# A change to a kernel

A Trainium2 kernel in raw Bass. Each change is traced through the code before it is run; then its result is given, and at the end why.

## The inputs

From the reference program:

~~~python
kernel_name = 'mk_flamingo_gated_d1_seqx_r8_4a3878'
~~~

The reference program's inputs, by name, type and shape:

~~~text
x: float32 [16, 128, 128]
ctx_1024: float32 [16, 128, 128]
g_xattn: float32 [1]
g_ffn: float32 [1]
L0_xattn_Wq: float32 [128, 128]
L0_xattn_bq: float32 [128]
L0_xattn_Wk: float32 [128, 128]
L0_xattn_bk: float32 [128]
L0_xattn_Wv: float32 [128, 128]
L0_xattn_bv: float32 [128]
L0_xattn_Wo: float32 [128, 128]
L0_xattn_bo: float32 [128]
L0_ffn_gate_w: float32 [128, 8]
L0_ffn_gate_b: float32 [8]
L0_ffn_w1: float32 [8, 128, 512]
L0_ffn_b1: float32 [8, 512]
L0_ffn_w2: float32 [8, 512, 128]
L0_ffn_b2: float32 [8, 128]
~~~

## The kernel

This version passes the check below. Parts that the changes do not touch are left out, as marked.

~~~python
import numpy as np
import concourse.bass as bass
from concourse import mybir
from contextlib import ExitStack
SEQS, QLEN, D = 16, 128, 128
HEADS, HD = 16, 8
EXPERTS, HID = 8, 512
TOKENS = SEQS * QLEN
P = 128
CHUNK = 4
CT = CHUNK * QLEN
CHUNKS = SEQS // CHUNK
PAIRS = HEADS // 2
TERMS = 6
SLOTS = 8
HALVES = 2
ROWS = 64
RING = 2
NPART = 3
VW = HD + 1
VZ = 2 * VW
HC = HID // P
CAP = TOKENS + P
TILES = TOKENS // P + EXPERTS - 1
XW = D + EXPERTS
RW = 144
SCALE_AT, SHIFT_AT, TOKEN_AT = XW, XW + 1, XW + 2
WROW = HID + HC * D + HC
WARM = 10
EPS = 1e-5
EXP_LEAST = -87.33654475
GROUP = CHUNK
GROUPS = SEQS // GROUP
EARLY = -(-((SEQS - GROUP) * QLEN - EXPERTS * (P - 1)) // P)
LATE = TILES - EARLY
FIRST_PACK = (("wk", D), ("bk", 1), ("wq", D), ("bq", 1), ("ident", P), ("bv", 1))
VALUE_PACK = (("wv", D),)
LATE_PACK = (("wo", D), ("wog", EXPERTS), ("gate_w", EXPERTS), ("centre", P), ("wo_rows", D), ("bo_col", 1),
             ("expert_no", EXPERTS), ("region", EXPERTS), ("upto", EXPERTS * EXPERTS), ("tiles_no", TILES),
             ("token_no", SEQS), ("row_no", 1), ("spare", RW))
HALF_PACK = (("identb", P), ("before", P))
ROW_PACK = (("bo", D), ("bog", EXPERTS), ("gate_b", EXPERTS), ("gates", 2))
TERM_PARTS = {"q": (0, 1, 2, 0, 1, 0), "k": (0, 0, 0, 1, 1, 2)}
def build(nc, io):
    fp32, bf16 = mybir.dt.float32, mybir.dt.bfloat16
    i32, u32 = mybir.dt.int32, mybir.dt.uint32
    ALU, ACT, AX = mybir.AluOpType, mybir.ActivationFunctionType, mybir.AxisListType
    ds = bass.ds
    rows_dram = nc.dram_tensor("rows_dram", [EXPERTS * CAP + P, RW], fp32, kind="Internal").ap()
    with ExitStack() as ctx:
        def sb(name, shape, dt=fp32):
            return ctx.enter_context(nc.sbuf_tensor(name, shape, dt))
        def sem(name):
            return ctx.enter_context(nc.semaphore(name))
# ... lines 55 to 57 left out
        def field(pack, fields, name, width=None):
            at = 0
            for n, w in fields:
                if n == name:
                    return packs[pack][:, at:at + (width or w)]
                at += w
# ... lines 64 to 69 left out
        identb, before = (field("half", HALF_PACK, n) for n, _ in HALF_PACK)
# ... lines 71 to 102 left out
        logit, top, shifted, escore, hit = (sb(n, E3) for n in ("logit", "top", "shifted", "escore", "hit"))
# ... lines 104 to 113 left out
        tile_e, tile_r, tile_at, tile_end = (sb(n, [P, LATE]) for n in ("tile_e", "tile_r", "tile_at", "tile_end"))
# ... lines 115 to 117 left out
        first_at = sb("first_at", [P, 1])
        tab = sb("tab", [1, 2 * TILES], i32)
        R, LOADS, FETCH = 6, 12, 4
        FLYING, HELD = 2, 3
# ... lines 122 to 124 left out
        def take(n, place_):
            used[place_] += n
            assert used[place_] <= spaces[place_].shape[-1]
            return spaces[place_][:, used[place_] - n:used[place_]]
# ... lines 129 to 135 left out
        pairs = [ctx.enter_context(nc.psum_tensor(f"pair{i}", [P, 2 * CT], fp32)) for i in range(3)]
        act_bank, dve_bank = (ctx.enter_context(nc.psum_tensor(f"bank{i}", [P, CT], fp32)) for i in (6, 7))
        bank = [pair[:, k * CT:(k + 1) * CT] for pair in pairs for k in range(2)]
# ... lines 139 to 144 left out
        gate_x = dve_bank[:, 392:392 + CHUNK * EXPERTS]
        ranks = dve_bank[:, 424:424 + (GROUP + 1) * EXPERTS].rearrange("p (t e) -> p t e", e=EXPERTS)
        s_first, s_wv, s_row, s_half, s_late, s_b2 = (
            sem(f"{n}_loaded") for n in ("first_pack", "value_pack", "row_pack", "half_pack", "late_pack", "b2_rows"))
# ... lines 149 to 163 left out
        s_pool, s_chain = sem("pool_own_order"), sem("dve_own_order")
        s_s1, s_mx, s_nm, s_mt, s_mtc = (sem(n) for n in (
            "score_halves_ready", "maxima_halves_taken", "max_split", "max_transposed", "max_copied"))
        s_mrow = [sem(f"max_rows_stored_{u}") for u in range(4)]
        s_s2, s_exp, s_pv, s_ot, s_ott = (sem(n) for n in (
            "shifted_halves_ready", "probs_halves_ready", "pv_done", "pv_evacuated", "pv_transposed"))
        s_rs, s_norm, s_ht, s_htc, s_wo, s_x1 = (sem(n) for n in (
            "sums_inverted", "heads_normalised", "heads_transposed", "headsT_ready", "output_projected", "x1_ready"))
        s_st2, s_ag2, s_veps2, s_rstd2 = (sem(n) for n in ("x1_stats_ready", "x1_moments_ready", "x1_veps_ready", "x1_rstd_ready"))
        s_shift, s_gexp, s_oh, s_rank, s_routed = (sem(n) for n in (
            "gate_logits_shifted", "gate_exp_ready", "choice_ready", "ranks_ready", "row_places_ready"))
        s_scat, s_scat_last = [sem(f"first_rows_scattered_{u}") for u in range(FLYING)], sem("last_rows_scattered")
        s_base = sem("next_group_bases_ready")
        s_token = sem("tokens_found")
        s_again = sem("rows_read_again_marked")
        s_taba, s_tabb = sem("early_table_ready"), sem("late_table_ready")
        s_tile = [sem(f"tile_loaded_{u}") for u in range(LOADS)]
        s_out = [sem(f"results_stored_{u}") for u in range(FLYING)]
        s_xb2_early = sem("early_rows_with_b2_ready")
        s_wexp, s_b2g, s_w1 = sem("expert_weights_loaded"), sem("b2_gated"), sem("w1_in_place")
        s_z, s_tt, s_ttc, s_up, s_ra, s_rv, s_down, s_xb2, s_res = (sem(n) for n in (
            "rows_scaled", "rows_transposed", "rowsT_ready", "hidden_ready", "relu_by_act", "relu_by_dve",
            "expert_out_ready", "rows_with_b2_ready", "result_ready"))
        class Order:
            def __init__(self, eng, s):
                self.eng, self.sem, self.n, self.at = eng, s, 0, {}
            def after(self, ins):
                self.mark(ins, None)
                self.eng.wait_ge(self.sem, self.n)
            def mark(self, ins, what):
                self.n += 1
                ins.then_inc(self.sem, 1)
                self.at[what] = self.n
            def need(self, what):
                self.eng.wait_ge(self.sem, self.at[what])
        def wait(eng, s, value):
            if value > 0:
                eng.wait_ge(s, value)
        def chunk(c):
            return slice(c * CHUNK, (c + 1) * CHUNK)
        def tok(u):
            return slice(u * QLEN, (u + 1) * QLEN)
        def seq_of(n):
            return n // CHUNK, tok(n % CHUNK)
        ALL_STACK = 16 * TERMS
        LAG_MT, LAG_S2, LAG_PV, LAG_HT = 1, 3, 4, 5
        ACT_ROWS = 2
        FRONT_K, FRONT_Q, FRONT_G = {2: 2, 6: 3}, {3: 2, 7: 3}, {4: 2, 8: 3}
        ROUTE, PLACE = {9: 0, 13: 1}, {11: 0, 15: 1}
        def items(n):
            return [n - lag if 0 <= n - lag < SEQS else None for lag in (0, LAG_MT, LAG_S2, LAG_PV, LAG_HT)]
        def pair_uses():
            for n in range(SEQS):
                q, _, s, _, _ = items(n)
                for t in range(HALVES):
                    if s is not None:
                        yield "shifted", s, t
                    if q is not None:
                        yield "score", q, t
                if n in FRONT_K:
                    yield "k", FRONT_K[n], 0
                if n in FRONT_Q:
                    yield "q", FRONT_Q[n], 0
        uses = list(pair_uses())
        home = {use: k % 3 for k, use in enumerate(uses)}
        ahead = {use: uses[k - 3] if k >= 3 else ("start", k, 0) for k, use in enumerate(uses)}
        for k, s in enumerate(range(SEQS - LAG_S2, SEQS)):
            for t, last in enumerate((("score", SEQS - 1, 0), ("shifted", SEQS - LAG_S2 - 1, 1))):
                home["shifted", s, t] = home[last]
                ahead["shifted", s, t] = ("shifted", s - 1, t) if k else last
        spare_pair = home["score", SEQS - 1, 1]
        assert sorted({home["shifted", SEQS - 1, 0], home["shifted", SEQS - 1, 1], spare_pair}) == [0, 1, 2]
        late_turned, late_projected = bank[2 * spare_pair], bank[2 * spare_pair + 1][:, 0:XW]
        late_sums = bank[2 * home["shifted", SEQS - 1, 0]][:, 0:HALVES * P].rearrange("p (t q) -> p t q", t=HALVES)
        late_ranks = bank[2 * home["shifted", SEQS - 1, 0] + 1][:, 0:(GROUP + 1) * EXPERTS].rearrange("p (t e) -> p t e", e=EXPERTS)
        last_turned = bank[2 * home["shifted", SEQS - 1, 1]][:, 0:HALVES * P]
        last_projected = bank[2 * home["shifted", SEQS - 1, 1] + 1][:, 0:XW]
        last_heads = bank[2 * home["shifted", SEQS - 1, 0]][:, 0:P]
        late_heads, late_max = late_turned[:, 0:P], late_turned[0:4 * PAIRS, P:P + P // 2].bitcast(bf16)
        def front_bank(n, c):
            if c < 2:
                return bank[{"k": (0, 3), "q": (2, 5)}[n][c]]
            return bank[2 * home[n, c, 0]]
        def turned_bank(c):
            return bank[(1, 4)[c]] if c < 2 else bank[2 * home["k", c, 0] + 1]
        def value_bank(c):
            return bank[6] if c < 2 else bank[2 * home["q", c, 0] + 1]
        def group(g):
            return slice(g * GROUP, (g + 1) * GROUP)
        def out_place(t):
            return bank[5 + (t - EARLY + 1) % 2][:, 0:D]
        block = ctx.enter_context(nc.Block())
        @block.sync
        def _(sp):
            def load_x(c):
                sp.dma_start(x[:, chunk(c), 0:D], io["x"][:, chunk(c), :]).then_inc(s_xin[c], 16)
            def load_ctx(c):
                sp.dma_start(ctxT[:, c * CT:(c + 1) * CT], io["ctxT"][:, c * CT:(c + 1) * CT]).then_inc(s_cin[c], 16)
            def slots(c):
                zeros = io["zeros"].to_broadcast([2 * HD, PAIRS * CT])
                for n, slot, source in (("k", 6, io["minus"]), ("k", 7, zeros), ("q", 6, zeros), ("q", 7, zeros)):
                    sp.dma_start(stack[n][slot:P:SLOTS, c].rearrange("r g t -> r (g t)"), source).then_inc(s_slots[c], 16)
            def fill(n, c, k):
                if k == 0:
                    sp.wait_ge(s_high[n], c + 1)
                elif k == 1 and c == 0:
                    sp.wait_ge(s_mid[n], 1)
                else:
                    sp.wait_ge(s_low[n], c + 1)
                for s in range(TERMS):
                    if TERM_PARTS[n][s] == k:
                        sp.dma_start(stack[n][s:P:SLOTS, c], part[n][c % RING][:, k, :]).then_inc(s_stack[n][c], 16)
            def fill_lower(n, c):
                fill(n, c, 1)
                fill(n, c, 2)
# ... lines 279 to 292 left out
            def padding():
                sp.dma_start(b2g[:, :, :].rearrange("p e d -> p (e d)"), io["b2"].to_broadcast([P, EXPERTS * D])).then_inc(s_b2, 16)
                sp.wait_ge(s_late, 16)
                fronts = rows_dram[0:EXPERTS * CAP, :].rearrange("(e r) w -> r e w", r=CAP)[0:P]
                sp.dma_start(fronts, spare.unsqueeze(1).to_broadcast([P, EXPERTS, RW])).then_inc(s_spare, 16)
                sp.dma_start(rows_dram[EXPERTS * CAP:EXPERTS * CAP + P, :], spare).then_inc(s_spare, 16)
# ... lines 299 to 310 left out
            def first_row(t):
                return sp.value_load(tab[0:1, TILES + t:TILES + t + 1], min_val=0, max_val=EXPERTS * CAP)
            def load_tile(t, first):
                wait(sp, s_z, t - FETCH + 1)
                sp.dma_start(rows[t], rows_dram[ds(first, P), :]).then_inc(s_tile[t % LOADS], 16)
            sp.wait_ge(s_taba, 1)
            for u in range(FLYING):
                sp.wait_ge(s_scat[u], 16 * len(range(u, SEQS - GROUP, FLYING)))
            for t in range(EARLY):
                load_tile(t, first_row(t))
            sp.wait_ge(s_tabb, 1)
            held = [first_row(t) for t in range(EARLY, EARLY + HELD)]
            sp.wait_ge(s_spare, 32)
            sp.wait_ge(s_scat_last, 16 * GROUP)
            for t in range(EARLY, TILES):
                load_tile(t, held[t - EARLY] if t < EARLY + HELD else first_row(t))
# ... lines 327 to 329 left out
        def _(pool):
            order = Order(pool, s_pool)
            G = nc.gpsimd
# ... lines 333 to 337 left out
            def powers(c):
                pool.wait_ge(s_veps, c + 1)
                G.tensor_tensor(rstd[:, chunk(c)], veps[:, chunk(c)], power[:, chunk(c)], ALU.pow).then_inc(s_rstd, 1)
                pool.wait_ge(s_rstd, c + 1)
                order.after(G.tensor_tensor(shift[:, chunk(c)], mv[:, chunk(c), 0], rstd[:, chunk(c)], ALU.mult))
                order.after(G.tensor_scalar(shift[:, chunk(c)], shift[:, chunk(c)], -1.0, 0.0, ALU.mult, ALU.add))
                G.tensor_tensor(std[:, chunk(c)], veps[:, chunk(c)], rstd[:, chunk(c)], ALU.mult).then_inc(s_shift1, 1)
            def normalise(c):
                wait(pool, s_xt, c - RING + 1)
                for b in range(CHUNK):
                    at = c * CHUNK + b
                    ins = G.tensor_scalar(xn[c % RING][:, b, :], x[:, at, 0:D], rstd[:, at:at + 1], shift[:, at:at + 1],
                                          ALU.mult, ALU.add)
                ins.then_inc(s_xn["pool"], 1)
            def lower_parts(n, c):
                pool.wait_ge(s_rest[n], c + 1)
                if c >= RING:
                    pool.wait_ge(s_stack[n][c - RING], ALL_STACK)
                order.after(G.tensor_copy(part[n][c % RING][:, 1, :], rest[n][c % RING][:, :]))
                G.tensor_tensor(part[n][c % RING][:, 2, :], rest[n][c % RING][:, :], part[n][c % RING][:, 1, :], ALU.subtract)\
                 .then_inc(s_low[n], 1)
            def add_bias(c):
                if c == 0:
                    pool.wait_ge(s_gates, 1)
                    pool.wait_ge(s_wog, 1)
                    order.after(G.tensor_tensor(box, box, gates[:, 0:1].to_broadcast([P, XW]), ALU.mult))
                pool.wait_ge(s_xg, c + 1)
                G.tensor_tensor(x[:, chunk(c), :], x[:, chunk(c), :], box.unsqueeze(1).to_broadcast([P, CHUNK, XW]), ALU.add)\
                 .then_inc(s_xb, 1)
            def powers2(g):
                pool.wait_ge(s_veps2, g + 1)
                G.tensor_tensor(rstd2[:, group(g)], veps2[:, group(g)], power[:, group(g)], ALU.pow).then_inc(s_rstd2, 1)
            def scatter(seqs):
                for t in seqs:
                    pool.wait_ge(s_routed, t // GROUP + 1)
                    if t < SEQS - 2 * GROUP:
                        wait(pool, s_scat[t % FLYING], 16 * (t // FLYING))
                    pool.indirect_dma_start(rows_dram, bass.IndirectOffsetOnAxis(ap=rowpos[:, t:t + 1], axis=0),
                                            routed[:, t, :], None).then_inc(s_scat[t % FLYING] if t < SEQS - GROUP else s_scat_last, 16)
            def split_max(n):
                pool.wait_ge(s_mx, HALVES * (n + 1))
                wait(pool, s_mt, n - 1)
                order.after(G.tensor_copy(nmax[n % 2][:, :, 0, :], smax[n % 2][:, :, :]))
                G.tensor_tensor(nmax[n % 2][:, :, 1, :], smax[n % 2][:, :, :], nmax[n % 2][:, :, 0, :], ALU.subtract)\
                 .then_inc(s_nm, 1)
            def gate_b2():
                pool.wait_ge(s_b2, 16)
                G.tensor_scalar(b2g[:, :, :].rearrange("p e d -> p (e d)"), b2g[:, :, :].rearrange("p e d -> p (e d)"),
                                gates[:, 1:2], 0.0, ALU.mult, ALU.add).then_inc(s_b2g, 1)
            powers(0)
            powers(1)
# ... lines 389 to 432 left out
            def find_tokens(t):
                if t == EARLY:
                    pool.wait_ge(s_again, 1)
                pool.wait_ge(s_tile[t % LOADS], 16 * (t // LOADS + 1))
                G.tensor_tensor(token[:, t:t + 1], rows[t][:, TOKEN_AT:TOKEN_AT + 1].bitcast(i32), again[:, t:t + 1], ALU.add)\
                 .then_inc(s_token, 1)
            def add_b2(t):
                e = pool.value_load(tab[0:1, t:t + 1], min_val=0, max_val=EXPERTS - 1)
                pool.wait_ge(s_tile[t % LOADS], 16 * (t // LOADS + 1))
                G.tensor_tensor(result[t], rows[t][:, 0:D], b2g[:, ds(e, 1), :].rearrange("p a d -> p (a d)"), ALU.add)                 .then_inc(s_xb2_early, 1)
            pool.wait_ge(s_taba, 1)
            pool.wait_ge(s_b2g, 1)
            for t in range(EARLY):
# ... lines 446 to 456 left out
        def _(act):
            A = nc.scalar.activation
# ... lines 459 to 467 left out
            def high(n, c):
                act.wait_ge(s_proj[n], c + 1)
                if c >= RING:
                    act.wait_ge(s_stack[n][c - RING], ALL_STACK)
                A(part[n][c % RING][:, 0, :], front_bank(n, c), ACT.Identity, bias=bk if n == "k" else bq)\
                    .then_inc(s_high[n], 1)
            def middle(n):
                act.wait_ge(s_rest[n], 1)
                A(part[n][0][:, 1, :], rest[n][0][:, :], ACT.Copy).then_inc(s_mid[n], 1)
            def turn_out(c):
                act.wait_ge(s_xt, c + 1)
                wait(act, s_xg, c - RING + 1)
                A(xnT[c % RING][:, :], turned_bank(c), ACT.Copy).then_inc(s_xtc, 1)
            def values(c):
                act.wait_ge(s_v, c + 1)
                for r in range(2):
                    at = r * (VZ + VW)
                    ins = A(vall[:, chunk(c), :, at:at + HD].rearrange("p b j d -> p (b j) d"),
                            value_bank(c).rearrange("p (m r d) -> p m r d", r=2, d=HD)[:, :, r, :], ACT.Copy)
                ins.then_inc(s_vc, 1)
# ... lines 488 to 507 left out
            def exponent(s, t):
                if t == 0:
                    wait(act, s_pv, s - 1)
                act.wait_ge(s_s2, HALVES * s + t + 1)
                A(probs[s % 2][:, t].rearrange("p h g q -> p (h g q)"), pairs[home["shifted", s, t]][:, :], ACT.Exp,
                  scale=HD ** -0.5).then_inc(s_exp, 1)
            def gate_exp(g):
                act.wait_ge(s_shift, g + 1)
                A(escore[:, group(g), :], shifted[:, group(g), :], ACT.Exp).then_inc(s_gexp, 1)
            def copy_max(m, turned=max_turned):
                wait(act, s_mrow[m % 4], 16 * (m // 4))
                if m >= 2:
                    act.wait_ge(s_mrow[(m - 2) % 4], 16 * ((m - 2) // 4 + 1))
                A(nmaxT[m % 2][:, :], turned, ACT.Copy).then_inc(s_mtc, 1)
            def copy_sums(v, out=pv_out):
                wait(act, s_ott, v - 1)
                A(oT[v % 2][:, :, :], out, ACT.Copy).then_inc(s_ot, 1)
            def copy_heads(h, turned=heads_turned):
                wait(act, s_wo, h)
                A(headsT[:, :], turned, ACT.Identity, bias=bv).then_inc(s_htc, 1)
            for n in range(SEQS):
# ... lines 529 to 547 left out
                if n - 1 in ROUTE:
                    gate_exp(ROUTE[n - 1])
                if s is not None:
                    exponent(s, 1)
# ... lines 552 to 572 left out
            exponent(15, 1)
            gate_exp(2)
            act.wait_ge(s_pv, 15)
            copy_sums(14)
# ... lines 577 to 584 left out
            def copy_w1(t):
                e = act.value_load(tab[0:1, t:t + 1], min_val=0, max_val=EXPERTS - 1)
                A(w1cur[t % R], wexp[:, ds(e, 1), HC * D:WROW].rearrange("p a w -> p (a w)"), ACT.Copy).then_inc(s_w1, 1)
            def scale_rows(t):
                act.wait_ge(s_tile[t % LOADS], 16 * (t // LOADS + 1))
                wait(act, s_tt, t - R + 1)
                A(scaled[t % R], rows[t][:, 0:D], ACT.Identity, bias=rows[t][:, SHIFT_AT:SHIFT_AT + 1],
                  scale=rows[t][:, SCALE_AT:SCALE_AT + 1]).then_inc(s_z, 1)
            def turn_rows(t):
                act.wait_ge(s_tt, t + 1)
                wait(act, s_up, t - R + 1)
                A(rowsT[t % R], bank[0][:, 0:P], ACT.Copy).then_inc(s_ttc, 1)
            def relu(t):
                act.wait_ge(s_up, t + 1)
                wait(act, s_down, t - R + 1)
                for c in range(HC if t < EARLY else HC - 1):
                    ins = A(hidT[t % R][:, c, :], bank[1 + t % 2][:, c * P:(c + 1) * P], ACT.Relu,
                            bias=w1cur[t % R][:, HID + c:HID + c + 1])
                ins.then_inc(s_ra, 1)
            act.wait_ge(s_taba, 1)
            act.wait_ge(s_wexp, 16 * EXPERTS)
            for t in range(EARLY):
                copy_w1(t)
                if t == 2:
                    gate_exp(GROUPS - 1)
            scale_rows(0)
            for t in range(TILES + 1):
                if t + 1 < TILES and t + 1 != EARLY:
                    scale_rows(t + 1)
                if t < TILES:
                    turn_rows(t)
                if t > 0:
                    relu(t - 1)
                if t + 1 == EARLY:
                    scale_rows(t + 1)
        @block.vector
        def _(dve):
            order = Order(dve, s_chain)
            V = nc.vector
            V.memset(onesb[:, :], 1.0).then_inc(s_ones, 1)
            V.memset(qst[:, 0].rearrange("p g t -> p (g t)").bitcast(fp32), 0.0).then_inc(s_clear["q"], 1)
            for g in range(GROUPS):
                V.memset(chosenb[g][:, GROUP, :], 0.0)
            V.memset(done[:, EXPERTS:EXPERTS + 1], 0.0)
            V.memset(again[:, 0:EARLY], 0)
            V.memset(limit[:, EXPERTS:EXPERTS + 1], float(EXPERTS * CAP + P))
            V.memset(routed[:, :, SCALE_AT:RW], 0.0)
            def first_stats(c):
                dve.wait_ge(s_xin[c], 16)
                for b in range(c * CHUNK, (c + 1) * CHUNK):
                    ins = V.bn_stats(stats[:, b, :], x[:, b, 0:D])
                order.after(ins)
                for b in range(c * CHUNK, (c + 1) * CHUNK):
                    ins = V.bn_aggr(mv[:, b, :], stats[:, b, :])
                order.after(ins)
                V.tensor_scalar(veps[:, chunk(c)], mv[:, chunk(c), 1], EPS, None, ALU.add).then_inc(s_veps, 1)
            def take_rest(n, c):
                dve.wait_ge(s_high[n], c + 1)
                wait(dve, s_low[n], c - RING + 1)
                V.scalar_tensor_tensor(out=rest[n][c % RING][:, :], in0=front_bank(n, c), scalar=bk if n == "k" else bq,
                                       in1=part[n][c % RING][:, 0, :], op0=ALU.add, op1=ALU.subtract).then_inc(s_rest[n], 1)
            def low_part(n):
                dve.wait_ge(s_mid[n], 1)
                V.tensor_tensor(part[n][0][:, 2, :], rest[n][0][:, :], part[n][0][:, 1, :], ALU.subtract).then_inc(s_low[n], 1)
            def x_gate(c, where):
                V.tensor_tensor(x[:, chunk(c), D:XW], where.rearrange("p (t e) -> p t e", e=EXPERTS),
                                std[:, chunk(c)].unsqueeze(2).to_broadcast([P, CHUNK, EXPERTS]), ALU.mult).then_inc(s_xg, 1)
# ... lines 652 to 669 left out
            def first_gates():
                dve.wait_ge(s_gox, 1)
                V.tensor_copy(wog, bank[7][:, 8:16])
                dve.wait_ge(s_row, 16)
                V.tensor_copy(bog, bank[7][:, 16:24]).then_inc(s_wog, 1)
                dve.wait_ge(s_shift1, 2)
                x_gate(0, bank[7][:, 64:96])
                x_gate(1, bank[7][:, 96:128])
                dve.wait_ge(s_gates, 1)
            def by_head(out):
                return out.rearrange("p (j w) -> p j w", w=32)[:, :, 0:VZ].rearrange("p j (r d) -> p j r d", r=2)
            def maxima(q, t):
                if t == 0:
                    wait(dve, s_nm, q - 1)
                dve.wait_ge(s_s1, HALVES * q + t + 1)
                V.reduce_max(smax[q % 2][:, :, CHUNK * t:CHUNK * (t + 1)],
                             pairs[home["score", q, t]][:, :].rearrange("p (h g k) -> p h g k", h=2, g=CHUNK), axis=AX.X)\
                    .then_inc(s_mx, 1)
            def moments(j):
                dve.wait_ge(s_x1, j + 1)
                V.bn_stats(stats2[:, j, :], routed[:, j, 0:D]).then_inc(s_st2, 1)
            def gather_moments(j):
                dve.wait_ge(s_st2, j + 1)
                V.bn_aggr(mv2[:, j, :], stats2[:, j, :]).then_inc(s_ag2, 1)
            def second_veps(g):
                dve.wait_ge(s_ag2, GROUP * (g + 1))
                V.tensor_scalar(veps2[:, group(g)], mv2[:, group(g), 1], EPS, None, ALU.add).then_inc(s_veps2, 1)
            GE = [P, GROUP, EXPERTS]
            def wide(a):
                return a.unsqueeze(2).to_broadcast(GE)
            def all_rows(a):
                return a.unsqueeze(1).to_broadcast(GE)
            def scale_logits(g):
                dve.wait_ge(s_rstd2, g + 1)
                of = group(g)
                order.mark(V.tensor_tensor(logit[:, of, :], routed[:, of, D:XW], wide(rstd2[:, of]), ALU.mult), "logit")
            def bias_logits(g):
                of = group(g)
                order.need("logit")
                order.mark(V.tensor_tensor(logit[:, of, :], logit[:, of, :], all_rows(gate_b), ALU.add), "logit")
            def sort_logits(g):
                order.need("logit")
                for t in range(g * GROUP, (g + 1) * GROUP):
                    ins = V.max(top[:, t, :], logit[:, t, :])
                order.mark(ins, "top")
            def shift_logits(g):
                of = group(g)
                order.need("top")
                V.tensor_tensor(shifted[:, of, :], top[:, of, :], top[:, of, 0:1].to_broadcast(GE), ALU.subtract)\
                 .then_inc(s_shift, 1)
            def find_experts(g):
                order.need("top")
                for t in range(g * GROUP, (g + 1) * GROUP):
                    ins = V.max_index(found[:, t, :], top[:, t, :], logit[:, t, :])
                order.mark(ins, "found")
            def how_far_apart(g):
                of = group(g)
                order.need("found")
                order.mark(V.tensor_tensor(apart[:, of], found[:, of, 1], found[:, of, 0], ALU.subtract), "apart")
            def take_lead(g):
                of = group(g)
                dve.wait_ge(s_shift, g + 1)
                order.need("apart")
                order.mark(V.scalar_tensor_tensor(out=lead[:, of], in0=shifted[:, of, 1], scalar=EXP_LEAST, in1=apart[:, of],
                                                  op0=ALU.is_gt, op1=ALU.mult), "lead")
            def pick_later(g):
                of = group(g)
                order.need("lead")
                order.mark(V.scalar_tensor_tensor(out=pickno[:, of], in0=lead[:, of], scalar=0.0, in1=found[:, of, 0],
                                                  op0=ALU.max, op1=ALU.add), "pick")
            def mark_choice(g):
                order.need("pick")
                V.tensor_tensor(chosenb[g][:, 0:GROUP, :], all_rows(expert_no), wide(pickno[:, group(g)]), ALU.is_equal)\
                 .then_inc(s_oh, 1)
            def sum_scores(g):
                of = group(g)
                dve.wait_ge(s_gexp, g + 1)
                V.reduce_sum(esum[:, of], escore[:, of, :], axis=AX.X)
                V.scalar_tensor_tensor(out=w_a[:, of], in0=lead[:, of], scalar=0.0, in1=escore[:, of, 1],
                                       op0=ALU.is_gt, op1=ALU.mult)
                order.mark(V.scalar_tensor_tensor(out=w_b[:, of], in0=lead[:, of], scalar=0.0, in1=escore[:, of, 0],
                                                  op0=ALU.is_le, op1=ALU.mult), "sums")
            def invert_sums(g):
                of = group(g)
                order.need("sums")
                V.reciprocal(erec[:, of], esum[:, of])
                order.mark(V.tensor_tensor(weight[:, of], w_a[:, of], w_b[:, of], ALU.add), "weight")
            def weigh_rows(g):
                of = group(g)
                order.need("weight")
                order.mark(V.tensor_tensor(weight[:, of], weight[:, of], erec[:, of], ALU.mult), "weight")
            def scale_rows(g):
                of = group(g)
                order.need("weight")
                order.mark(V.tensor_tensor(routed[:, of, SCALE_AT], weight[:, of], rstd2[:, of], ALU.mult), "scale")
            def shift_rows(g):
                of = group(g)
                order.need("scale")
                V.scalar_tensor_tensor(out=routed[:, of, SHIFT_AT], in0=mv2[:, of, 0], scalar=-1.0, in1=routed[:, of, SCALE_AT],
                                       op0=ALU.mult, op1=ALU.mult)
            def base(g):
                return region if g == 0 else bases[:, g, :] if g < GROUPS else limit[:, 0:EXPERTS]
            def add_bases(g, ranks=ranks):
                of = group(g)
                order.mark(V.tensor_tensor(hit[:, of, :], ranks[:, 0:GROUP, :], all_rows(base(g)), ALU.add), "hit")
                V.tensor_tensor(base(g + 1), ranks[:, GROUP, :], base(g), ALU.add).then_inc(s_base, 1)
            def keep_chosen(g):
                of = group(g)
                order.need("hit")
                order.mark(V.tensor_tensor(hit[:, of, :], hit[:, of, :], chosenb[g][:, 0:GROUP, :], ALU.mult), "hit")
            def sum_places(g):
                of = group(g)
                order.need("hit")
                order.mark(V.reduce_sum(place[:, of], hit[:, of, :], axis=AX.X), "place")
            def round_places(g):
                of = group(g)
                order.need("place")
                V.tensor_copy(rowpos[:, of], place[:, of]).then_inc(s_routed, 1)
            E88 = [P, EXPERTS, EXPERTS]
            def find_ends(tiles, of_each):
                shape = [P, tiles, EXPERTS]
                order.after(V.tensor_tensor(tab8[:, :, :], upto, of_each.unsqueeze(1).to_broadcast(E88), ALU.mult))
                order.after(V.reduce_sum(ends[:, :], tab8[:, :, :], axis=AX.X))
                order.after(V.tensor_tensor(past[:, 0:tiles, :], ends[:, :].unsqueeze(1).to_broadcast(shape),
                                            tiles_no[:, 0:tiles].unsqueeze(2).to_broadcast(shape), ALU.is_le))
                order.after(V.reduce_sum(tile_e[:, 0:tiles], past[:, 0:tiles, :], axis=AX.X))
            def sum_steps(tiles):
                shape = [P, tiles, EXPERTS]
                V.tensor_tensor(past_limit[:, :, :], past[:, :, :], limit_step[:, :].unsqueeze(1).to_broadcast(shape), ALU.mult)
                order.after(V.tensor_tensor(past[:, 0:tiles, :], past[:, 0:tiles, :],
                                            adjust[:, :].unsqueeze(1).to_broadcast(shape), ALU.mult))
                order.after(V.reduce_sum(tile_r[:, 0:tiles], past[:, 0:tiles, :], axis=AX.X))
            E5 = [P, EARLY, EXPERTS]
            early_past_ends = past[:, 0:EARLY, :]
            def count_early():
                dve.wait_ge(s_base, GROUPS - 1)
                order.mark(V.tensor_tensor(count_i[:, :], base(GROUPS - 1), region, ALU.subtract), "count")
            def whole_tiles():
                order.need("count")
                order.mark(V.tensor_scalar(count_i[:, :], count_i[:, :], 7, None, ALU.arith_shift_right), "count")
            def keep_whole():
                order.need("count")
                order.mark(V.tensor_copy(full[:, :], count_i[:, :]), "full")
            def strip_by_whole():
                order.need("full")
                order.mark(V.tensor_scalar(adjust[:, :], full[:, :], -float(P), float(CAP), ALU.mult, ALU.add), "adjust")
            def whole_up_to():
                order.mark(V.tensor_tensor(tab8[:, :, :], upto, full[:, :].unsqueeze(1).to_broadcast(E88), ALU.mult), "tab8")
            def early_ends():
                order.need("tab8")
                order.mark(V.reduce_sum(ends[:, :], tab8[:, :, :], axis=AX.X), "ends")
            def early_past():
                order.need("ends")
                order.mark(V.tensor_tensor(early_past_ends, ends[:, :].unsqueeze(1).to_broadcast(E5),
                                           tiles_no[:, 0:EARLY].unsqueeze(2).to_broadcast(E5), ALU.is_le), "past")
            def early_expert():
                order.need("past")
                order.mark(V.reduce_sum(tile_e[:, 0:EARLY], early_past_ends, axis=AX.X), "early_expert")
            def early_steps():
                order.need("early_expert")
                order.mark(V.tensor_tensor(early_past_ends, early_past_ends, adjust[:, :].unsqueeze(1).to_broadcast(E5), ALU.mult),
                           "steps")
            def early_experts_out():
                V.tensor_scalar(tab[:, 0:EARLY], tile_e[0:1, 0:EARLY], float(EXPERTS - 1), None, ALU.min)
            def early_rows():
                order.need("steps")
                order.mark(V.reduce_sum(tile_r[:, 0:EARLY], early_past_ends, axis=AX.X), "early_rows")
            def early_starts():
                order.mark(V.tensor_scalar(tile_at[:, 0:EARLY], tiles_no[:, 0:EARLY], float(P), float(P), ALU.mult, ALU.add),
                           "early_starts")
            def early_rows_out():
                order.need("early_rows")
                order.need("early_starts")
                V.tensor_tensor(tab[:, TILES:TILES + EARLY], tile_at[0:1, 0:EARLY], tile_r[0:1, 0:EARLY], ALU.add).then_inc(s_taba, 1)
            def early_done():
                order.after(V.tensor_tensor(behind[:, :], full[:, :], ends[:, :], ALU.subtract))
                order.after(V.tensor_scalar(behind[:, :], behind[:, :], float(EARLY), 0.0, ALU.add, ALU.max))
                order.after(V.tensor_tensor(done[:, 0:EXPERTS], behind[:, :], full[:, :], ALU.min))
                order.after(V.tensor_tensor(behind[:, :], done[:, 1:EXPERTS + 1], done[:, 0:EXPERTS], ALU.subtract))
                V.tensor_scalar(first_at[:, :], done[:, 0:1], float(P), float(P), ALU.mult, ALU.add)
            def late_table():
                dve.wait_ge(s_base, GROUPS)
                V.tensor_tensor(limit_step[:, :], limit[:, 1:EXPERTS + 1], limit[:, 0:EXPERTS], ALU.subtract)
                order.after(V.scalar_tensor_tensor(out=count_i[:, :], in0=limit[:, 0:EXPERTS], scalar=float(P - 1), in1=region,
                                                   op0=ALU.add, op1=ALU.subtract))
                order.after(V.tensor_scalar(count_i[:, :], count_i[:, :], 7, None, ALU.arith_shift_right))
                order.after(V.tensor_copy(left[:, :], count_i[:, :]))
                order.after(V.tensor_tensor(left[:, :], left[:, :], done[:, 0:EXPERTS], ALU.subtract))
                order.after(V.tensor_tensor(adjust[:, :], behind[:, :], left[:, :], ALU.subtract))
                order.after(V.tensor_scalar(adjust[:, :], adjust[:, :], float(P), float(CAP), ALU.mult, ALU.add))
                find_ends(LATE, left[:, :])
                sum_steps(LATE)
                order.after(V.tensor_scalar(tile_at[:, :], tiles_no[:, 0:LATE], float(P), first_at[:, 0:1], ALU.mult, ALU.add))
                order.after(V.tensor_tensor(tile_r[:, :], tile_at[:, :], tile_r[:, :], ALU.add))
                order.after(V.reduce_sum(tile_end[:, :], past_limit[:, :, :], axis=AX.X))
                order.after(V.tensor_scalar(tile_end[:, :], tile_end[:, :], limit[:, 0:1], -float(P), ALU.add, ALU.add))
                V.tensor_scalar(tab[:, EARLY:TILES], tile_e[0:1, :], float(EXPERTS - 1), None, ALU.min)
                V.tensor_tensor(tab[:, TILES + EARLY:2 * TILES], tile_r[0:1, :], tile_end[0:1, :], ALU.min).then_inc(s_tabb, 1)
                order.after(V.tensor_tensor(tile_at[:, :], tile_r[:, :], tile_end[:, :], ALU.subtract))
                V.tensor_scalar(again[:, EARLY:TILES], tile_at[:, :], row_no, float(TOKENS), ALU.is_gt, ALU.mult).then_inc(s_again, 1)
            def weighted_heads(v, out=pv_turned):
                turned = by_head(out)
                wait(dve, s_norm, v - 1)
                V.reciprocal(rsum[v % 2][:, :, :], turned[:, :, :, HD]).then_inc(s_rs, 1)
                dve.wait_ge(s_rs, v + 1)
                wait(dve, s_ht, v - 1)
                V.tensor_tensor(heads_out[v % 2][:, :, :, :], turned[:, :, :, 0:HD],
                                rsum[v % 2][:, :, :].unsqueeze(3).to_broadcast([P, PAIRS, 2, HD]), ALU.mult).then_inc(s_norm, 1)
            def add_x(h, projected=projected):
                dve.wait_ge(s_xb, h // CHUNK + 1)
                V.scalar_tensor_tensor(out=routed[:, h, 0:XW], in0=projected, scalar=gates[:, 0:1], in1=x[:, h, :],
                                       op0=ALU.mult, op1=ALU.add).then_inc(s_x1, 1)
            for n in range(SEQS):
# ... lines 883 to 890 left out
                if g1 is not None:
                    shift_logits(g1)
                    find_experts(g1)
                if g2 is not None:
# ... lines 895 to 946 left out
                if g2 is not None:
                    add_bases(g2)
                    weigh_rows(g2)
            dve.wait_ge(s_ott, 12)
            dve.wait_ge(s_wo, 11)
            dve.wait_ge(s_rank, 2)
            weighted_heads(11)
            add_x(10)
            weigh_rows(1)
            add_bases(1)
            moments(10)
            scale_rows(1)
            keep_chosen(1)
            gather_moments(10)
            shift_rows(1)
            sum_places(1)
            round_places(1)
            dve.wait_ge(s_wo, 12)
# ... lines 965 to 972 left out
            sort_logits(2)
            shift_logits(2)
            find_experts(2)
            how_far_apart(2)
# ... lines 977 to 985 left out
            sum_scores(2)
            keep_chosen(2)
            invert_sums(2)
            sum_places(2)
            weigh_rows(2)
            moments(12)
            scale_rows(2)
            gather_moments(12)
            shift_rows(2)
            round_places(2)
            dve.wait_ge(s_ott, 15)
            weighted_heads(14)
            dve.wait_ge(s_ott, 16)
            weighted_heads(15, last_turned)
            dve.wait_ge(s_wo, 14)
            add_x(13, late_projected)
            moments(13)
            gather_moments(13)
            dve.wait_ge(s_wo, 15)
            add_x(14, last_projected)
            moments(14)
            gather_moments(14)
            dve.wait_ge(s_wo, 16)
            add_x(15, late_projected)
            moments(SEQS - 1)
            gather_moments(SEQS - 1)
            second_veps(GROUPS - 1)
            count_early()
            whole_tiles()
            keep_whole()
            strip_by_whole()
            whole_up_to()
            early_ends()
            scale_logits(GROUPS - 1)
            early_past()
            bias_logits(GROUPS - 1)
            early_expert()
            sort_logits(GROUPS - 1)
            early_steps()
            shift_logits(GROUPS - 1)
            early_experts_out()
            find_experts(GROUPS - 1)
            early_rows()
            early_starts()
            how_far_apart(GROUPS - 1)
            early_rows_out()
            take_lead(GROUPS - 1)
            pick_later(GROUPS - 1)
            mark_choice(GROUPS - 1)
            sum_scores(GROUPS - 1)
            invert_sums(GROUPS - 1)
            weigh_rows(GROUPS - 1)
            scale_rows(GROUPS - 1)
            dve.wait_ge(s_rank, GROUPS)
            add_bases(GROUPS - 1)
            shift_rows(GROUPS - 1)
            keep_chosen(GROUPS - 1)
            sum_places(GROUPS - 1)
            round_places(GROUPS - 1)
            early_done()
            late_table()
            def expert_of(t):
                return dve.value_load(tab[0:1, t:t + 1], min_val=0, max_val=EXPERTS - 1)
            def copy_w1(t, e):
                wait(dve, s_up, t - R + 1)
                wait(dve, s_ra, t - R + 1)
                V.tensor_copy(w1cur[t % R], wexp[:, ds(e, 1), HC * D:WROW].rearrange("p a w -> p (a w)")).then_inc(s_w1, 1)
            def add_b2(t, e):
                dve.wait_ge(s_b2g, 1)
                dve.wait_ge(s_tile[t % LOADS], 16 * (t // LOADS + 1))
                V.tensor_tensor(result[t], rows[t][:, 0:D], b2g[:, ds(e, 1), :].rearrange("p a d -> p (a d)"), ALU.add)\
                 .then_inc(s_xb2, 1)
            def relu(t):
                dve.wait_ge(s_up, t + 1)
                dve.wait_ge(s_w1, t + 1)
                c = HC - 1
                V.tensor_scalar(hidT[t % R][:, c, :], bank[3 + t % 2][:, 0:P], w1cur[t % R][:, HID + c:HID + c + 1], 0.0,
                                ALU.add, ALU.max).then_inc(s_rv, 1)
            def add_out(t):
                dve.wait_ge(s_down, t + 1)
                if t < EARLY:
                    dve.wait_ge(s_xb2_early, t + 1)
                else:
                    dve.wait_ge(s_xb2, t - EARLY + 1)
                V.scalar_tensor_tensor(out=result[t], in0=out_place(t), scalar=gates[:, 1:2], in1=result[t],
                                       op0=ALU.mult, op1=ALU.add).then_inc(s_res, 1)
            dve.wait_ge(s_tabb, 1)
            dve.wait_ge(s_w1, EARLY)
            AHEAD = 2
# ... lines 1075 to 1093 left out
        def _(pe):
            M, T = nc.tensor.matmul, nc.tensor.transpose
            def project_k(c):
                pe.wait_ge(s_cin[c], 16)
                M(front_bank("k", c), wk, ctxT[:, c * CT:(c + 1) * CT], start=True, stop=True).then_inc(s_proj["k"], 1)
            def turn_x(c):
                for t in range(CHUNK):
                    ins = T(turned_bank(c)[:, t * P:(t + 1) * P], xn[c % RING][:, t, :], ident)
                ins.then_inc(s_xt, 1)
            def project_q(c):
                pe.wait_ge(s_xtc, c + 1)
                M(front_bank("q", c), wq, xnT[c % RING][:, :], start=True, stop=True).then_inc(s_proj["q"], 1)
            def project_v(c):
                for b in range(CHUNK):
                    at = c * CHUNK + b
                    ins = M(value_bank(c)[:, b * D:(b + 1) * D], ctxT[:, at * QLEN:(at + 1) * QLEN], wv, start=True, stop=True)
                ins.then_inc(s_v, 1)
            def gate_of_x(c, where):
                for b in range(CHUNK):
                    ins = M(where[:, b * EXPERTS:(b + 1) * EXPERTS], xnT[c % RING][:, tok(b)], gate_w, start=True, stop=True)
                return ins
            def keep_warm(times, where=bank[5]):
                for k in range(times):
                    M(where, onesb[:, :], onesb[:, 0:1].to_broadcast([P, CT]), start=True, stop=True)
# ... lines 1118 to 1140 left out
            def rows64(hp):
                return slice(ROWS * hp, ROWS * (hp + 1))
# ... lines 1143 to 1176 left out
            def shifted_scores(s, t):
                c, u = seq_of(s)
                if t == 0:
                    pe.wait_ge(s_mrow[s % 4], 16 * (s // 4 + 1))
                pair_free(("shifted", s, t))
                out = pairs[home["shifted", s, t]]
                for g in range(CHUNK * t, CHUNK * (t + 1)):
                    for hp in range(2):
                        at = CT * hp + P * (g % CHUNK)
                        ins = M(out[:, at:at + P], kst[rows64(hp), c, g, u], qst[rows64(hp), c, g, u], start=True, stop=True)
                ins.then_inc(s_s2, 1)
            def rank(g, ranks=ranks):
                pe.wait_ge(s_oh, g + 1)
                M(ranks, before, chosenb[g][:, :, :], start=True, stop=False)
                for b in range(GROUP):
                    ins = M(ranks[:, b + 1:, :], onesb[:, :], chosenb[g][:, b:b + 1, :].to_broadcast([P, GROUP - b, EXPERTS]),
                            start=False, stop=b == GROUP - 1)
                ins.then_inc(s_rank, 1)
            def weigh_values(v, pv_out=pv_out):
                pe.wait_ge(s_exp, HALVES * (v + 1))
                pe.wait_ge(s_vc, v // CHUNK + 1)
                for half in range(HALVES):
                    for r in range(2):
                        for j in range(CHUNK):
                            ins = M(pv_out[32 * j:32 * j + VZ, half, :], vall[:, v, CHUNK * half + j, VZ * r:VZ * (r + 1)],
                                    probs[v % 2][:, half, r, j, :], start=r == 0, stop=r == 1)
                ins.then_inc(s_pv, 1)
            def turn_max(m, out=max_turned):
                pe.wait_ge(s_nm, m + 1)
                T(out, nmax[m % 2][:, :, :, :].rearrange("p h s g -> p (h s g)"), identb).then_inc(s_mt, 1)
            def turn_heads(h, out=heads_turned):
                pe.wait_ge(s_norm, h + 1)
                T(out, heads_out[h % 2][:, :, :, :].rearrange("p j r d -> p (j r d)"), ident).then_inc(s_ht, 1)
            def turn_sums(v, out=pv_turned):
                pe.wait_ge(s_ot, v + 1)
                for half in range(HALVES):
                    ins = T(out[:, half * P:(half + 1) * P], oT[v % 2][:, half, :], ident)
                ins.then_inc(s_ott, 1)
            def project_out(h, out=projected):
                pe.wait_ge(s_htc, h + 1)
                M(out, headsT[:, :], wox, start=True, stop=True).then_inc(s_wo, 1)
# ... lines 1218 to 1296 left out
            weigh_values(15, late_sums)
            turn_sums(14)
            pe.wait_ge(s_x1, 13)
            project_out(13, late_projected)
            turn_sums(15, last_turned)
            pe.wait_ge(s_htc, 14)
            turn_heads(14, late_heads)
            pe.wait_ge(s_ot, 16)
            turn_heads(15, last_heads)
            project_out(14, last_projected)
            pe.wait_ge(s_x1, 14)
            project_out(15, late_projected)
            pe.wait_ge(s_x1, SEQS)
            keep_warm(8, bank[2 * home["shifted", SEQS - 1, 0]])
            rank(GROUPS - 1)
            pe.wait_ge(s_wexp, 16 * EXPERTS)
            def turn_rows(t):
                pe.wait_ge(s_z, t + 1)
                wait(pe, s_ttc, t)
                T(bank[0][:, 0:P], scaled[t % R], ident).then_inc(s_tt, 1)
            def up(t):
                pe.wait_ge(s_ttc, t + 1)
                pe.wait_ge(s_w1, t + 1)
                wait(pe, s_ra, t - 1)
                wait(pe, s_rv, t - 1 - EARLY)
                for c in range(HC):
                    out = bank[1 + t % 2][:, c * P:(c + 1) * P] if t < EARLY or c < HC - 1 else bank[3 + t % 2][:, 0:P]
                    ins = M(out, w1cur[t % R][:, c * P:(c + 1) * P], rowsT[t % R], start=True, stop=True)
                ins.then_inc(s_up, 1)
            def down(t):
                if t == EARLY:
                    pe.wait_ge(s_tabb, 1)
                e = pe.value_load(tab[0:1, t:t + 1], min_val=0, max_val=EXPERTS - 1)
                wait(pe, s_res, t - 1)
                if t >= EARLY:
                    pe.wait_ge(s_rv, t - EARLY + 1)
                pe.wait_ge(s_ra, t + 1)
                for c in range(HC):
                    ins = M(out_place(t), hidT[t % R][:, c, :], wexp[:, ds(e, 1), c * D:(c + 1) * D].rearrange("p a d -> p (a d)"),
                            start=c == 0, stop=c == HC - 1)
                ins.then_inc(s_down, 1)
# ... lines 1338 to 1344 left out
def kernel(x, ctx_1024, g_xattn, g_ffn, L0_xattn_Wq, L0_xattn_bq, L0_xattn_Wk, L0_xattn_bk, L0_xattn_Wv, L0_xattn_bv,
# ... lines 1346 to 1353 left out
    def by_parity(w):
        return w.reshape(PAIRS, 2, HD, -1).transpose(1, 2, 0, 3).reshape(D, -1)
# ... lines 1356 to 1360 left out
    values = {
# ... lines 1362 to 1368 left out
        "expert_no": np.tile(e.astype(f), (P, 1)), "region": np.tile((e * CAP + P).astype(f), (P, 1)),
        "upto": np.tile((e[None, :] <= e[:, None]).astype(f).reshape(1, -1), (P, 1)),
        "tiles_no": np.tile(np.arange(TILES, dtype=f), (P, 1)),
# ... lines 1372 to 1384 left out
    for name, v in arrays.items():
        v = np.ascontiguousarray(v)
        feed[f"in_{name}"] = v
        io[name] = nc.dram_tensor(f"in_{name}", v.shape, mybir.dt.from_np(v.dtype), kind="ExternalInput").ap()
    io["out"] = nc.dram_tensor("out", [TOKENS, D], mybir.dt.float32, kind="ExternalOutput").ap()
# ... lines 1390 to 1393 left out
~~~

## The check

Each version is built for the chip and then run in the instruction-level simulator with its race detector on. The run must end, and the outputs must be finite and agree with the reference within bounds. A version can fail by a data race, a semaphore race, a deadlock, NaN or inf, wrong values, a read of memory that it has not written, or a refusal by the build. The simulator fills memory that was never written with NaN and refuses most reads of bytes that still belong to an earlier tile.

## Change 1, to the kernel above

~~~diff
--- before.py
+++ after.py
@@ -176,7 +176,7 @@
         s_base = sem("next_group_bases_ready")
         s_token = sem("tokens_found")
         s_again = sem("rows_read_again_marked")
-        s_taba, s_tabb = sem("early_table_ready"), sem("late_table_ready")
+        s_early_e, s_taba, s_tabb = (sem(n) for n in ("early_experts_ready", "early_table_ready", "late_table_ready"))
         s_tile = [sem(f"tile_loaded_{u}") for u in range(LOADS)]
         s_out = [sem(f"results_stored_{u}") for u in range(FLYING)]
         s_xb2_early = sem("early_rows_with_b2_ready")
@@ -601,12 +601,11 @@
                     ins = A(hidT[t % R][:, c, :], bank[1 + t % 2][:, c * P:(c + 1) * P], ACT.Relu,
                             bias=w1cur[t % R][:, HID + c:HID + c + 1])
                 ins.then_inc(s_ra, 1)
-            act.wait_ge(s_taba, 1)
+            gate_exp(GROUPS - 1)
+            act.wait_ge(s_early_e, 1)
             act.wait_ge(s_wexp, 16 * EXPERTS)
             for t in range(EARLY):
                 copy_w1(t)
-                if t == 2:
-                    gate_exp(GROUPS - 1)
             scale_rows(0)
             for t in range(TILES + 1):
                 if t + 1 < TILES and t + 1 != EARLY:
@@ -830,7 +829,7 @@
                 order.mark(V.tensor_tensor(early_past_ends, early_past_ends, adjust[:, :].unsqueeze(1).to_broadcast(E5), ALU.mult),
                            "steps")
             def early_experts_out():
-                V.tensor_scalar(tab[:, 0:EARLY], tile_e[0:1, 0:EARLY], float(EXPERTS - 1), None, ALU.min)
+                V.tensor_scalar(tab[:, 0:EARLY], tile_e[0:1, 0:EARLY], float(EXPERTS - 1), None, ALU.min).then_inc(s_early_e, 1)
             def early_rows():
                 order.need("steps")
                 order.mark(V.reduce_sum(tile_r[:, 0:EARLY], early_past_ends, axis=AX.X), "early_rows")
@@ -1001,17 +1000,17 @@
             add_x(13, late_projected)
             moments(13)
             gather_moments(13)
+            count_early()
             dve.wait_ge(s_wo, 15)
             add_x(14, last_projected)
             moments(14)
             gather_moments(14)
+            whole_tiles()
             dve.wait_ge(s_wo, 16)
             add_x(15, late_projected)
             moments(SEQS - 1)
             gather_moments(SEQS - 1)
             second_veps(GROUPS - 1)
-            count_early()
-            whole_tiles()
             keep_whole()
             strip_by_whole()
             whole_up_to()
@@ -1021,9 +1020,9 @@
             bias_logits(GROUPS - 1)
             early_expert()
             sort_logits(GROUPS - 1)
+            early_experts_out()
+            shift_logits(GROUPS - 1)
             early_steps()
-            shift_logits(GROUPS - 1)
-            early_experts_out()
             find_experts(GROUPS - 1)
             early_rows()
             early_starts()
@@ -1034,13 +1033,13 @@
             mark_choice(GROUPS - 1)
             sum_scores(GROUPS - 1)
             invert_sums(GROUPS - 1)
-            weigh_rows(GROUPS - 1)
-            scale_rows(GROUPS - 1)
             dve.wait_ge(s_rank, GROUPS)
             add_bases(GROUPS - 1)
+            weigh_rows(GROUPS - 1)
+            keep_chosen(GROUPS - 1)
+            scale_rows(GROUPS - 1)
+            sum_places(GROUPS - 1)
             shift_rows(GROUPS - 1)
-            keep_chosen(GROUPS - 1)
-            sum_places(GROUPS - 1)
             round_places(GROUPS - 1)
             early_done()
             late_table()
~~~

### Trace

1. The hunks, in order.
 - Semaphores: `s_early_e` is added; `s_taba` and `s_tabb` keep their names.
 - ScalarE tail: `gate_exp(GROUPS - 1)` moves ahead of the weight copies, and the wait on `s_taba` becomes `act.wait_ge(s_early_e, 1)`.
 - `early_experts_out`: its write of `tab[:, 0:EARLY]` now increments `s_early_e`.
 - VectorE: `count_early` and `whole_tiles` move up between the `add_x` calls (`count_i`).
 - VectorE: `early_experts_out` moves before `shift_logits` and `early_steps` (`tile_e`, `tab`, `past`).
 - VectorE: `add_bases(3)` moves before `weigh_rows(3)`, and `keep_chosen`, `scale_rows`, `sum_places` and `shift_rows` interleave.

2. Constants: GROUPS = 4, TILES = 23, EARLY = ceil((1536 - 1016)/128) = ceil(4.06) = 5, LATE = 18.

3. `s_early_e` has one increment, to 1, and one wait for 1. One more semaphore is small against the 256 on the core, of which some are reserved; the total cannot be formed from the printed lines.

4. ScalarE now reads `tab[0, 0:5]` after `s_early_e`. Does anything else write those columns? `early_rows_out` writes `tab[:, 23:28]` and `late_table` writes 5:23 and 28:46. The ranges are disjoint, and the increment sits on the engine instruction that writes 0:5. Closed for `copy_w1(0..4)`.

5. Later ScalarE work formerly sat behind `s_taba`. `scale_rows(0)` waits on `s_tile[0]`, whose load SP issues after `s_taba`. `turn_rows` and `relu` follow `s_tt` and `s_up`, which depend on `scale_rows`. `copy_w1` writes `w1cur[0..4]`, slots of R = 6; if these bytes are carved from shared space through `take`, earlier users matter. The `take` arenas are partly left out, so which older tensor underlies `w1cur` is not shown. The new release comes after `early_expert`, behind `s_wo` 16 and `s_x1` on VectorE. It precedes the old release by `early_steps`, `find_experts`, `early_rows`, `how_far_apart` and similar work on routing tensors only.

6. Readers of `tab` that wait on `s_taba` are SP and Pool; PE `down(t)` for t < 5 reads `tab[0, t]` behind `s_ra`, hence after ScalarE's wait on `s_early_e`. `add_b2` on Pool waits on `s_taba`: does that cover the 0:5 write? `s_taba` rides on a VectorE instruction issued after `early_experts_out`. Between them, `early_rows` needs "steps" and `early_rows_out` needs "early_rows", all on VectorE. `early_experts_out` has no order mark in either version. The Trainium skill describes VectorE as strict FIFO, so completion follows issue, and several instructions stand between.

7. Does `early_experts_out` read `tile_e` after it lands? It has no `need`. `early_expert` marks "early_expert". Formerly `early_steps` ran `order.need("early_expert")` before `early_experts_out`. In the new order:

 ```
 early_expert()
 sort_logits(GROUPS - 1)
 early_experts_out()
 shift_logits(GROUPS - 1)
 early_steps()
 ```

 `sort_logits` begins with `order.need("logit")`. Which number is that? `bias_logits` marked "logit" before `early_expert` marked its own, so the need is n - 1 relative to `early_expert`. It does not cover it. `sort_logits` then issues four `V.max`, the last marked "top", with no wait on that mark before `early_experts_out`.

8. Could another wait intervene? `early_experts_out` contains only the `tensor_scalar`; `shift_logits`, with `need("top")`, follows it and would have covered `early_expert`. So the read of `tile_e[0:1, 0:5]` is issued with no semaphore wait on the `reduce_sum` that wrote it. The Trainium skill states that the DRAIN does not make a same-engine read-after-write safe and that a semaphore is required, although one intervening op removes staleness as measured. Four `V.max` intervene, so stale values are unlikely on silicon, but nothing in the semaphores orders the pair.

9. The moved count: `count_early` waits `s_base` 3, set by `add_bases(2)` earlier. `whole_tiles` needs "count", and `keep_whole` needs the later "count". `count_i` has no other user in between. Closed.

10. `gate_exp(3)` waits `s_shift` 4, produced by `shift_logits(3)`, which waits on nothing from the later ScalarE work. `s_early_e` precedes it on VectorE. No cycle. `sum_scores(3)` waits `s_gexp` 4, now earlier. Closed.

11. Last hunk: `add_bases` marks "hit"; `weigh_rows` needs "weight"; `keep_chosen` needs "hit"; `scale_rows` needs the newer "weight"; `sum_places` needs "hit"; `shift_rows` needs "scale"; `round_places` needs "place". Is `shift_rows` complete when `s_routed` fires? It carries no increment in either version; formerly `keep_chosen`, `sum_places` and `round_places` followed it. Now only `round_places` does, with `need("place")`, whose number is older than `shift_rows`. The scatter's wait is on `round_places`, later on the same FIFO engine; `round_places(2)` also directly follows `shift_rows(2)` in the printed code, so this neighbour is the weaker suspicion.

12. Weighing: the lost `need("early_expert")` before the `tile_e` read is unordered on every schedule, and a detector that follows semaphores would meet it. The forecast is a data race on `tile_e`, between `early_expert` and `early_experts_out`.

Verdict before the run: it fails with a data race (chance of passing: 8 in 100).

### Result

The version failed with a data race.

~~~text
RaceCondition: Single-core race (core 0)
READ(tile_e) without proper synchronization with prior op WRITE(tile_e) which is DVE instruction #277, but this READ is only synchronized with DVE instructions through #276.
Prior Instruction I-2250 : DVE TensorReduce wait:S[dve_own_order]>=58 out=[dt.float32@tile_e_set:[[18, 128], [1, 5]]] in=[dt.float32@past_set:[[144, 128], [8, 5], [1, 8]]] op=AluOpType.add axis=AxisListType.X  update:S[dve_own_order]++1
Current Instruction I-2256 : DVE TensorScalarPtr out=[dt.int32@tab_set:[[46, 1], [1, 5]]] in=[dt.float32@tile_e_set:[[18, 1], [1, 5]], 7] op0=AluOpType.min reverse0=False op1=AluOpType.bypass reverse1=False apply_transpose=False is_tensor_scalar_addr=False is_scalar_tensor_tensor=False is_tensor_tensor_scan=False negate_second_output=False  update:S[early_experts_ready]++1
~~~

## Trying a fix

Steps 7, 8 and 12 found this fault. The prior instruction, DVE #277, I-2250, is `early_expert`; the current one, I-2256, is `early_experts_out`. "Through #276" is the coverage of the "logit" wait. The repair must supply the "early_expert" wait that the move left behind in `early_steps`.

~~~diff
--- before.py
+++ after.py
@@ -830,4 +830,5 @@
                            "steps")
             def early_experts_out():
+                order.need("early_expert")
                 V.tensor_scalar(tab[:, 0:EARLY], tile_e[0:1, 0:EARLY], float(EXPERTS - 1), None, ALU.min).then_inc(s_early_e, 1)
             def early_rows():
~~~

`order.need("early_expert")` makes VectorE wait for the mark of the `reduce_sum` before it reads `tile_e`. The mark is issued earlier on the same engine, so the wait cannot deadlock, and it adds no increment. The remaining risk is a hidden fault: the earlier release of `copy_w1` if `w1cur` shares bytes with an older tensor, or `shift_rows(3)` close before `round_places(3)`. The printed order for group 2 already has that second neighbour, so passing is likely. Chance of passing: 88 in 100.

The patched version passed the check.

The run confirms that the missing wait on "early_expert" was the fault the checker met; the patched version was not run on a chip. It cures the fault by waiting on the writer's own mark, and gives up no part of the change. Running `shift_logits` first would also do, through `need("top")`, but would take back part of the reordering. The forecast's risk about `w1cur` rests on left-out lines.

## Why change 1 failed

Before the change, `early_steps` ran first, and its need protected the read. The Trainium skill's page on VectorE gives the rule: issue order does not make a same-engine read-after-write safe; a semaphore does. It also measured that one intervening op removes the staleness. Four `V.max` stand between, so a chip would likely read fresh bytes and mainly the checker objects.

The trace in hindsight. The forecast was right, with the right pair; steps 7 and 8 decided it. One reason in step 6 is false: `down(t)` issues its `value_load` of `tab` before its `pe.wait_ge(s_ra, t + 1)`, so the read for t = 0 is not behind `s_ra`. What can put it after ScalarE's wait on `s_early_e` is the wait on `s_z` in `turn_rows` or those on `s_ttc` and `s_w1` in `up`, if these calls come before `down`; the lines that order them are left out. The forecast does not rest on this.

Step 5 rested on left-out lines for the storage of `w1cur`. The second suspicion, step 11's `shift_rows` before `round_places`, and the earlier ScalarE release stand unchanged in the patched version, so the checker accepts them; that settles nothing about a chip.

To carry over. When a call on VectorE is moved earlier, list the waits of the calls it jumps over, and check by mark number that a wait still standing before it covers the writer of each operand it reads.
